# Two-layer graph attention network with gated, graph-convolution and relational feed-forward stages

A Trainium2 kernel in raw Bass, and a series of changes to it. Each change is traced through the code, then its result is given.

The kernel runs node features of 256 nodes by 768 columns through two graph attention layers of eight heads each, with feed-forward stages between and after them. SP loads weight chunks, ACT, DVE and Pool split them into high and low parts, and the PE multiplies the parts into eight named PSUM banks: heads use banks 3 to 6, the running sum over heads lives in banks 0 to 2, and bank 7 serves short-lived products. Beside the heads, edges are taken in sixteen batches of four groups: the PE makes rows in bank 7, ACT copies them to `rows`, and Pool adds them to a DRAM table by indirect DMA. Each engine runs its own instruction stream, and only counted semaphores such as `h_kept`, `h_high`, `b_rows`, `b_kept` and `w_used` order one engine's buffer use against another's.

## The inputs

The reference program's inputs, by name, type and shape:

~~~text
x: float32 [256, 768]
src: int32 [8192]
dst: int32 [8192]
edge_type_34: int32 [8192]
L0_gnn_W1: float32 [768, 6144]
L0_gnn_a_src1: float32 [8, 768]
L0_gnn_a_dst1: float32 [8, 768]
L0_gnn_b1: float32 [6144]
L0_gnn_W2: float32 [6144, 768]
L0_gnn_a_src2: float32 [1, 768]
L0_gnn_a_dst2: float32 [1, 768]
L0_gnn_b2: float32 [768]
L0_ffn_fc1_w: float32 [96, 768]
L0_ffn_fc1_b: float32 [96]
L0_ffn_fc2_w: float32 [768, 96]
L0_ffn_fc2_b: float32 [768]
L0_ffn_gate_pair: float32 [6, 2, 768]
L0_ffn_atom_in_w: float32 [5, 96, 768]
L0_ffn_atom_in_b: float32 [5, 96]
L0_ffn_atom_out_w: float32 [5, 768, 96]
L0_ffn_atom_out_b: float32 [5, 768]
L0_ffn_balance_bias: float32 [6, 2]
L1_gnn_W1: float32 [768, 6144]
L1_gnn_a_src1: float32 [8, 768]
L1_gnn_a_dst1: float32 [8, 768]
L1_gnn_b1: float32 [6144]
L1_gnn_W2: float32 [6144, 768]
L1_gnn_a_src2: float32 [1, 768]
L1_gnn_a_dst2: float32 [1, 768]
L1_gnn_b2: float32 [768]
L1_ffn_W1: float32 [512, 768]
L1_ffn_b1: float32 [512]
L1_ffn_W2: float32 [768, 512]
L1_ffn_b2: float32 [768]
L1_ffn_Wo: float32 [768, 768]
L1_ffn_bo: float32 [768]
L1_ffn_gamma: float32 [768]
L1_ffn_beta: float32 [768]
L2_gnn_W: float32 [768, 768]
L2_gnn_b: float32 [768]
L2_ffn_router_w: float32 [768, 8]
L2_ffn_router_b: float32 [8]
L2_ffn_w1: float32 [8, 768, 64]
L2_ffn_w2: float32 [8, 768, 64]
L2_ffn_w3: float32 [8, 64, 768]
L3_gnn_W_rel: float32 [34, 768, 768]
L3_gnn_W_root: float32 [768, 768]
L3_gnn_b_rgcn: float32 [768]
L3_gnn_W_gcn: float32 [768, 768]
L3_gnn_b_gcn: float32 [768]
L3_ffn_Wr: float32 [768, 8]
L3_ffn_br: float32 [8]
L3_ffn_W1: float32 [8, 768, 96]
L3_ffn_b1: float32 [8, 96]
L3_ffn_W2: float32 [8, 96, 768]
L3_ffn_b2: float32 [8, 768]
L3_ffn_ln_g: float32 [768]
L3_ffn_ln_b: float32 [768]
~~~

## The kernel

This version passes the check below. Parts that the changes do not touch are left out, as marked.

~~~python
from contextlib import ExitStack, contextmanager
import numpy as np
import concourse.bass as bass
from concourse import mybir
FP32 = mybir.dt.float32
BF16 = mybir.dt.bfloat16
FP32R = mybir.dt.float32r
INT32 = mybir.dt.int32
UINT32 = mybir.dt.uint32
ALU = mybir.AluOpType
ACT = mybir.ActivationFunctionType
AX = mybir.AxisListType
P = 128
N = 256
M = N // P
D = 768
K = D // P
E = 8192
ET = E // P
G = 4
HEADS = 8
REL = 34
HALF = D // 2
NONE = -1.0e30
LN_EPS = 1e-5
DUMP = REL * N
ROWS = DUMP + 2 * N
NCLS, ATOMS, FH = 6, 5, 96
INNER = 512
# ... lines 30 to 32 left out
    def __init__(self, eng, sem):
        self.eng, self.sem, self.base, self.n = eng, sem, 0, 0
    def __call__(self, ins):
        ins.then_inc(self.sem, 1)
        self.n += 1
        self.eng.wait_ge(self.sem, self.base + self.n)
    @contextmanager
    def loop(self, first, last, each):
        before = self.n
        with self.eng.Fori(first, last) as i:
            self.base, self.n = (i - first) * each + before, 0
            yield i
            assert self.n == each, self.n
        self.base, self.n = 0, before + (last - first) * each
def gnn_ffn_kernel(nc, t):
    ctx = ExitStack()
    with ctx:
        def sb(name, shape, dt=FP32):
            return ctx.enter_context(nc.sbuf_tensor(name, shape, dt))
        def sem(name):
            return ctx.enter_context(nc.semaphore(name))
# ... lines 54 to 129 left out
        def batches(buf):
            return buf[:, 0:G * N].bitcast(BF16).rearrange("p (a g n) -> p a g n", a=2, g=G)
        all_src, all_dst = batches(spare), batches(a_bc[:, :, :].rearrange("p a n -> p (a n)"))
        hrow = prob[0:FH + 1, 0, :]
        bank = [ctx.enter_context(nc.psum_tensor(f"bank{i}", [P, 512], FP32)) for i in range(8)]
        table = nc.dram_tensor("table", (ROWS, N), FP32, kind="Internal").ap()
# ... lines 136 to 168 left out
        def nth(c):
            return c - 1 if c < C_GAT[1] else c - 3
        NTH_GAT = (0, 18)
        SHAPES = {C_FFN0: (P, (3, 3), (ATOMS + 1) * FH), C_FFN0 + 1: (FH + 1, (3, 3), D), C_FFN1: (P, (3, 3), INNER),
                  C_FFN1 + 1: (P, (3, 1), D), C_FFN2: (P, (3, 3), INNER), C_FFN2 + 1: (P, (3, 3), INNER),
                  C_FFN2 + 2: (P, (3, 1), D), C_FFN3 + 1: (HID3 + 1, (3, 3), D), C_FFN3 + 2: (HID3 + 1, (1, 1), D)}
        WHOLE = (P, (3, 3), D)
        def used(c):
            return c + 3
        NCONST = 7
        LD_MID = {1: 16 * 3, 2: 16 * 6, 3: 16 * 11}
        def row_tiles(dram, n):
            return dram.rearrange("(k p) n -> p k n", p=n)
        def flat(ap):
            return ap.rearrange("p a b -> p (a b)")
        NODE_BANKS = [[(3, 0, 512, 0), (5, 0, 256, 512)], [(6, 0, 512, 0), (7, 0, 256, 512)]]
        SUM_BANKS = [[(0, 0, 512, 0), (2, 0, 256, 512)], [(1, 0, 512, 0), (2, 256, 512, 512)]]
        HT3 = [[flat(ap[0:HID3 + 1, 2 * j:2 * j + 2, :]) for ap in (hid_hi, hid_lo)] for j in range(3)] + \
              [[ap[0:HID3 + 1, 0, 0:512] for ap in (h_hi, h_lo)]]
        ZT = [flat(ap[0:FH + 1, 2:6, :])[:, 0:ATOMS * P] for ap in (hid_hi, hid_lo)]
        REL_A = [alpha, prob]
        REL_T = [(hid_hi, hid_lo), (xT_hi, xT_lo)]
# ... lines 191 to 196 left out
            def load(n, dram, shape=WHOLE):
                rows_, tiles, cols = shape
                for p in range(2):
                    sp.wait_ge(w_high[p], n)
                    sp.wait_ge(w_low[p], n)
                    sp.dma_start(w_in[0:rows_, p, 0:tiles[p], 0:cols],
                                 row_tiles(dram, rows_)[:, p * tiles[0]:p * tiles[0] + tiles[p], :]).then_inc(w_full[p], 16)
            def load_chunk(c, dram):
                load(nth(c), dram, SHAPES.get(c, WHOLE))
            def gat(layer):
                w1, w2, n0 = t[f"L{layer}_gnn_W1"], t[f"L{layer}_gnn_W2"], NTH_GAT[layer]
                load(n0 + 1, w1[:, 0:D])
                if layer == 0:
                    sp.wait_ge(zeroed, 1)
                    sp.dma_start(table.rearrange("(p t) n -> p t n", p=P),
                                 zrow[:, :].unsqueeze(1).to_broadcast([P, ROWS // P, N])).then_inc(cleared, 16)
                with sp.Fori(0, HEADS - 1) as h:
                    load(h * 2 + (n0 + 2), w1[:, bass.ds((h + 1) * D, D)])
                    load(h * 2 + (n0 + 3), w2[bass.ds(h * D, D), :])
                load(n0 + 2 * HEADS, w2[(HEADS - 1) * D:HEADS * D, :])
# ... lines 217 to 239 left out
        def _(pool):
# ... lines 241 to 257 left out
            pool.iota(pcol[:, :], pattern=[[0, 1]], base=DUMP, channel_multiplier=1,
                      allow_small_or_imprecise_dtypes=True).then_inc(consts, 1)
            pool.iota(iota8[:, :], pattern=[[1, 8]], base=-8, channel_multiplier=0,
                      allow_small_or_imprecise_dtypes=True).then_inc(consts, 1)
            def low(n, half, shape=WHOLE):
                rows_, tiles, cols = shape
                pool.wait_ge(w_high[1], n + 1)
                pool.tensor_tensor(w_lo[0:rows_, half, 3:3 + tiles[1], 0:cols], w_in[0:rows_, 1, 0:tiles[1], 0:cols],
                                   w_hi[0:rows_, half, 3:3 + tiles[1], 0:cols].bitcast(FP32), ALU.subtract).then_inc(w_low[1], 1)
            def low_chunk(c):
                low(nth(c), c % 2, SHAPES.get(c, WHOLE))
            def index(b):
                pool.wait_ge(e_added, b * (16 * G) + 16)
                pool.wait_ge(b_first, b + 1)
                step(pool.tensor_tensor(row_f[:, :], spill[:, bass.ds(b * G, G)], first[:, :], ALU.mult))
# ... lines 273 to 276 left out
            def add(b, g):
                pool.wait_ge(b_kept, b * 2 + (g // 2 + 1))
                pool.wait_ge(e_added, b * (16 * G) + (16 * g + 16))
                pool.sem_inc(b_turn, 1)
                pool.indirect_dma_start(
                    out=table, out_offset=bass.IndirectOffsetOnAxis(ap=row_i[:, g:g + 1], axis=0),
                    in_=rows[:, g, :], in_offset=None, compute_op=ALU.add).then_inc(e_added, 16)
            def batch(b):
                index(b)
                for g in range(G):
                    add(b, g)
            def gat(layer):
                n0, b0 = NTH_GAT[layer], layer * HEADS
                def head(h):
                    low(h * 2 + (n0 + 2), 0)
                    batch(h + (b0 - 1))
                    low(h * 2 + (n0 + 3), 1)
                for half in range(2):
                    low(n0 + 2 + half, half)
                with step.loop(1, HEADS - 1, 3) as h:
                    head(h)
                low(n0 + 2 * HEADS, 1)
                batch(HEADS - 2 + b0)
                batch(HEADS - 1 + b0)
# ... lines 301 to 304 left out
            pool.indirect_dma_start(
                out=table, out_offset=bass.IndirectOffsetOnAxis(ap=dump_i[:, :], axis=0),
                in_=zrow[:, :], in_offset=None, compute_op=ALU.add).then_inc(e_added, 16)
            gat(0)
            low_chunk(C_FFN0)
# ... lines 310 to 320 left out
        def _(pe):
            def mm(out, lhsT, rhs, start=True, stop=True, **kw):
                return pe.matmul(out, lhsT, rhs, start=start, stop=stop, **kw)
            def mm3(outs, lhsT, start, stop, **kw):
                for a in range(2):
                    for out, rhs in outs:
                        for b in range(2 - a):
                            last = mm(out, lhsT[a], rhs[b], start and a + b == 0, stop and a == 1, **kw)
                return last
            def part(hi, lo, *idx):
                return hi[idx], lo[idx]
            def weights(n):
                for p in range(2):
                    pe.wait_ge(w_low[p], n + 1)
            def chunk(c):
                weights(nth(c))
            def seed(banks):
                for b in banks:
                    last = mm(bank[b][:, :], zero[:, 0:P], zero[:, :], True, False, skip_group_check=True)
                return last
            def transposed(i):
                for m in range(M):
                    pe.wait_ge(ln_xn, 2 * i + m + 1)
                    for j in range(3):
                        for k in (2 * j, 2 * j + 1):
                            last = pe.transpose(bank[3 + j][:, (k % 2) * N + m * P:(k % 2) * N + (m + 1) * P],
                                                xn[:, m, k * P:(k + 1) * P], ident[:, :])
                        if m == M - 1:
                            last.then_inc(ln_t, 1)
                pe.wait_ge(ln_low, 3 * i + 3)
            def nodes(m, banks, lhs, rhs):
                n = len(lhs)
                for k in range(n):
                    last = mm3([(bank[b][:, c0:c1], rhs(k, o, o + c1 - c0)) for (b, c0, c1, o) in banks[m]],
                               lhs[k], k == 0, k == n - 1)
                return last
            def add(m, lhs, rhs, end=False):
                n = len(lhs)
                for k in range(n):
                    last = mm3([(bank[b][:, c0:c1], rhs(k, o, o + c1 - c0)) for (b, c0, c1, o) in SUM_BANKS[m]],
                               lhs[k], False, end and k == n - 1, skip_group_check=True)
                return last
            def node_tile(hi, lo, m, ks):
                return [(hi[:, k, m * P:(m + 1) * P], lo[:, k, m * P:(m + 1) * P]) for k in range(ks)]
            def of_w(half, rows_=P):
                return lambda k, c0, c1: (w_hi[0:rows_, half, k, c0:c1], w_lo[0:rows_, half, k, c0:c1])
            def of_h(sm, c0, c1):
                return h_hi[:, sm, c0:c1], h_lo[:, sm, c0:c1]
            def batch_keys(b):
                pe.wait_ge(b_hot, b + 1)
                for g in range(G):
                    last = mm(bank[7][:, g * P:(g + 1) * P], ones[:, :], kdiag[:, g, :])
                last.then_inc(b_key, 1)
            def batch_rows(b, j):
                pe.wait_ge(b_same, b + 1)
                if j == 1:
                    pe.wait_ge(b_kept, b * 2 + 1)
                for g in range(2):
                    last = mm(bank[7][:, g * N:(g + 1) * N], same[:, 2 * j + g, :], osrc[:, 2 * j + g, :])
                last.then_inc(b_rows, 1)
            def spread(u):
                pe.wait_ge(scored, u + 1)
                for m in range(M):
                    last = mm(bank[7][:, m * P:(m + 1) * P], scal[:, m:m + 1].to_broadcast([P, P]), ident[:, :])
                last.then_inc(src_row, 1)
            def turn(u):
                pe.wait_ge(normed, u + 1)
                for sm in range(M):
                    for m in range(M):
                        last = pe.transpose(bank[7][:, sm * N + m * P:sm * N + (m + 1) * P], alpha[:, m, sm * P:(sm + 1) * P], ident[:, :])
                last.then_inc(aT_mm, 1)
            def parts_kept(u):
                pe.wait_ge(aT_low, u + 1)
                pe.wait_ge(h_low, u + 1)
            def gat(layer):
                c0, n0, b0 = C_GAT[layer], NTH_GAT[layer], layer * HEADS
                def up(h, n, first=False):
                    weights(n)
                    for m, banks in ((0, (5, 6)), (1, (3, 4))):
                        if not first:
                            pe.wait_ge(z_kept, (h + HEADS * layer) * 3 + (-2 if m == 0 else 0))
                        if m == 1 and not first:
                            batch_rows(h + (b0 - 1), 0)
                        for k in range(K):
                            if m == 1 and k == K // 2 and not first:
                                batch_rows(h + (b0 - 1), 1)
                            last = mm3([(bank[banks[j]][:, 0:HALF], part(w_hi, w_lo, slice(0, P), 0, k, slice(j * HALF, (j + 1) * HALF)))
                                        for j in range(2)],
                                       part(xT_hi, xT_lo, slice(0, P), k, slice(m * P, (m + 1) * P)), k == 0, k == K - 1)
                        last.then_inc(*((h_mm, 1) if m == 0 else (w_used, 2 if first else 1)))
                def down(h, n, i0, i1, last_head=False):
                    for i in range(i0, i1):
                        m, k = i // K, i % K
                        if m == 0 and k % 2 == 0:
                            pe.wait_ge(hid_low, (h + HEADS * layer) * 3 + (k // 2 + 1))
                        if m == 0 and k % 3 == 0:
                            pe.wait_ge(w_low[k // 3], n + 1)
                        last = mm3([(bank[b][:, c0_:c1], of_w(1)(k, o, o + c1 - c0_)) for (b, c0_, c1, o) in SUM_BANKS[m]],
                                   part(hid_hi, hid_lo, slice(0, P), k, slice(m * P, (m + 1) * P)), False,
                                   last_head and k == K - 1, skip_group_check=True)
                    if i1 == M * K:
                        last.then_inc(w_used, 2 if last_head else 1)
                def attend(h):
                    for j, b in enumerate((5, 3, 4)):
                        for k in (2 * j, 2 * j + 1):
                            for sm in range(M):
                                last = mm3([(bank[b][:, (k % 2) * N:(k % 2 + 1) * N], part(aT_hi, aT_lo, slice(0, P), sm))],
                                           of_h(sm, k * P, (k + 1) * P), sm == 0, sm == M - 1)
                        last.then_inc(att_mm, 1)
                up(0, n0 + 1, True)
                if layer == 0:
                    pe.wait_ge(e_mask, 1)
                seed((0, 1, 2))
                spread(9 * layer)
                turn(9 * layer)
                parts_kept(9 * layer)
                attend(0)
                with pe.Fori(1, HEADS) as h:
                    batch_keys(h + (b0 - 1))
                    up(h, h * 2 + n0)
                    down(h - 1, h * 2 + (n0 + 1), 0, 3)
                    pe.wait_ge(b_kept, h * 2 + 2 * b0)
                    spread(h + 9 * layer)
                    down(h - 1, h * 2 + (n0 + 1), 3, 11)
                    turn(h + 9 * layer)
                    down(h - 1, h * 2 + (n0 + 1), 11, M * K)
                    parts_kept(h + 9 * layer)
                    attend(h)
                batch_keys(HEADS - 1 + b0)
                down(HEADS - 1, n0 + 2 * HEADS, 0, K, True)
                batch_rows(HEADS - 1 + b0, 0)
                down(HEADS - 1, n0 + 2 * HEADS, K, K + K // 2, True)
                batch_rows(HEADS - 1 + b0, 1)
                down(HEADS - 1, n0 + 2 * HEADS, K + K // 2, M * K, True)
                pe.wait_ge(b_kept, 2 * HEADS + 2 * b0)
                spread(HEADS + 9 * layer)
                turn(HEADS + 9 * layer)
                parts_kept(HEADS + 9 * layer)
                for m in range(M):
                    nodes(m, NODE_BANKS, [part(aT_hi, aT_lo, slice(0, P), sm, slice(m * P, (m + 1) * P)) for sm in range(M)],
                          of_h).then_inc(att2_mm, 1)
            pe.wait_ge(consts, NCONST)
            seed((0,)).then_inc(e_used, 2)
            transposed(0)
            with pe.Fori(0, ET // (2 * G)) as i:
                for half in range(2):
                    pe.wait_ge(e_hot, i * 2 + (half + 1))
                    for g in range(G):
                        for m in range(M):
                            last = mm(bank[0][:, m * N:(m + 1) * N], all_dst[:, half, g, m * P:(m + 1) * P], all_src[:, half, g, :],
                                      False, False, skip_group_check=True)
                    last.then_inc(e_used, 1)
            mm(bank[0][:, :], zero[:, 0:P], zero[:, :], False, True, skip_group_check=True).then_inc(e_cnt, 1)
            gat(0)
            transposed(1)
# ... lines 476 to 484 left out
            pe.wait_ge(f_dve[0], 3)
            mm(bank[5][0:FH + 1, 0:2 * NCLS], ones[0:NCLS, 0:FH + 1], flat(wdiag[:, :, :])).then_inc(f_mm[0], 1)
            pe.wait_ge(f_dve[0], 7)
            chunk(C_FFN0 + 1)
# ... lines 489 to 492 left out
            transposed(2)
            gat(1)
            transposed(3)
            def columns(count, half, hi, lo, ks, first_bank, marks):
                for c in range(count):
                    for k in range(ks):
                        last = mm3([(bank[first_bank + c // 2][:, (c % 2) * N:(c % 2 + 1) * N], part(hi, lo, slice(0, P), k))],
                                   of_w(half)(k, c * P, (c + 1) * P), k == 0, k == ks - 1)
                    if c % 2:
                        last.then_inc(marks[c // 2], 1)
            chunk(C_FFN1)
            columns(INNER // P, 0, xT_hi, xT_lo, K, 3, (f_mm[1], w_used))
            for sm in range(M):
                for m in range(M):
                    last = pe.transpose(bank[1][:, sm * N + m * P:sm * N + (m + 1) * P], cnt[:, 0, m, sm * P:(sm + 1) * P], ident[:, :])
            last.then_inc(e_cntT, 1)
            pe.wait_ge(f_dve[1], 2)
            chunk(C_FFN1 + 1)
            columns(K, 1, hid_hi, hid_lo, INNER // P, 5, (f_mm[1], f_mm[1], w_used))
            pe.wait_ge(f_dve[1], 5)
            chunk(C_FFN1 + 2)
            nodes(0, NODE_BANKS, node_tile(xT_hi, xT_lo, 0, K), of_w(0)).then_inc(f_mm[1], 1)
            nodes(1, NODE_BANKS, node_tile(xT_hi, xT_lo, 1, K), of_w(0)).then_inc(w_used, 1)
            def gcn(s, half, c):
                chunk(c)
# ... lines 518 to 524 left out
            def router(s):
                pe.wait_ge(rw_low, s - 1)
                for m in range(M):
                    for k in range(K):
                        last = mm3([(bank[6][:, m * 8:(m + 1) * 8], part(rw_hi, rw_lo, slice(0, P), slice(k * 8, (k + 1) * 8)))],
                                   part(xT_hi, xT_lo, slice(0, P), k, slice(m * P, (m + 1) * P)), k == 0, k == K - 1)
                last.then_inc(f_mm[s], 1)
# ... lines 532 to 558 left out
            def turn_rel(r, half):
                pe.wait_ge(r_norm, r + 1)
                for sm in range(M):
                    for m in range(M):
                        last = pe.transpose(bank[7][:, sm * N + m * P:sm * N + (m + 1) * P], REL_A[half][:, m, sm * P:(sm + 1) * P], ident[:, :])
                last.then_inc(r_t, 1)
            def mean(r):
                pe.wait_ge(r_tlow, r + 1)
                for j in range(3):
# ... lines 568 to 571 left out
                    last.then_inc(r_mm, 1)
            def relation(r, half, ahead=True, end=False):
                if ahead:
                    turn_rel(r + 1, 1 - half)
# ... lines 576 to 612 left out
        def _(act):
            act.dma_start(bias_bc[:, :], t["L0_gnn_b2"].partition_broadcast(P)).then_inc(ld_bias, 16)
            act.dma_start(b1c[:, 0, :], t["L0_gnn_b1"]).then_inc(ld_const, 16)
            act.dma_start(b1c[:, 1, :], t["L1_gnn_b1"]).then_inc(ld_const, 16)
            act.dma_start(bb[:, :], t["L0_ffn_balance_bias"]).then_inc(ld_const, 16)
            act.dma_start(sbias[0:FH, 0:ATOMS + 1], t["ffn0_bias"]).then_inc(ld_const, 16)
            act.dma_start(sbias[:, 6:10], t["L1_ffn_b1"]).then_inc(ld_const, 16)
            act.dma_start(sbias[:, 10:16], t["L1_ffn_b2"]).then_inc(ld_const, 16)
            def row_bc(out, dram, mark):
                act.dma_start(out, dram.partition_broadcast(P)).then_inc(mark, 16)
            def load_heads(layer, h):
                for j, a in enumerate(("a_src1", "a_dst1")):
                    row_bc(a_bc[:, j, :], t[f"L{layer}_gnn_{a}"][bass.ds(h, 1), :].rearrange("a n -> (a n)"), ld_a)
            def load_last(layer):
                for j, a in enumerate(("a_src2", "a_dst2")):
                    row_bc(a_bc[:, j, :], t[f"L{layer}_gnn_{a}"][0, :], ld_a)
            def keep(out, ps, mark, func=ACT.Copy, **kw):
                act.activation(out, ps, func, **kw).then_inc(mark, 1)
            def high(n, free, half, shape=WHOLE):
                rows_, tiles, cols = shape
                act.wait_ge(w_used, free)
                for p in range(2):
                    act.wait_ge(w_full[p], n * 16)
                    keep(w_hi[0:rows_, half, 3 * p:3 * p + tiles[p], 0:cols], w_in[0:rows_, p, 0:tiles[p], 0:cols], w_high[p])
            def high_chunk(c):
                high(nth(c), used(c - 2), c % 2, SHAPES.get(c, WHOLE))
            deviations = [0]
            def deviation(*tiles):
                for m in tiles:
                    deviations[0] += 1
                    act.wait_ge(ln_var, deviations[0])
                    keep(std[:, m:m + 1], mv[:, m, 1:2], ln_std, ACT.Sqrt, bias=LN_EPS)
            def transposed(i):
                for j in range(3):
                    act.wait_ge(ln_t, 3 * i + j + 1)
                    keep(flat(xT_hi[:, 2 * j:2 * j + 2, :]), bank[3 + j][:, :], ln_high)
            def attend(u, ahead):
                act.wait_ge(masked, u + 1)
                for m in range(M):
                    keep(prob[:, m, :], score[:, m, :], exped, ACT.Exp, bias=small[:, m:m + 1])
                ahead()
                act.wait_ge(aT_mm, u + 1)
                keep(flat(aT_hi[:, :, :]), bank[7][:, :], aT_high)
            def gat(layer, after):
                c0, n0, b0 = C_GAT[layer], NTH_GAT[layer], layer * HEADS
                def batch_rows(b, j):
                    if j == 0:
                        act.wait_ge(e_added, b * (16 * G) + 16)
                    act.wait_ge(b_rows, b * 2 + (j + 1))
                    keep(flat(rows[:, 2 * j:2 * j + 2, :]), bank[7][:, :], b_kept)
                def head(h, ahead, first_head=False, last_head=False):
                    u = h + 9 * layer
                    for m, banks in ((0, (5, 6)), (1, (3, 4))):
                        if m == 0:
                            act.wait_ge(h_mm, h + (HEADS * layer + 1))
                        else:
                            act.wait_ge(w_used, h * 2 + used(c0))
                        for out, mark in ((h_sb, h_kept), (h_hi, h_high)):
                            for j in range(2):
                                keep(out[:, m, j * HALF:(j + 1) * HALF], bank[banks[j]][:, 0:HALF], mark)
                        if m == 0 and not first_head:
                            for j in range(2):
                                batch_rows(h + (b0 - 1), j)
                    if not last_head:
                        high(h * 2 + (n0 + 2), h * 2 + (c0 + 3), 0)
                    attend(u, ahead)
                    n2 = n0 + 2 * HEADS if last_head else h * 2 + (n0 + 3)
                    if last_head:
                        high(n2, h * 2 + (c0 + 4), 1)
                    a = (h + HEADS * layer) * 3
                    for j, b in enumerate((5, 3, 4)):
                        act.wait_ge(att_mm, a + (j + 1))
                        for k in (2 * j, 2 * j + 1):
                            last = act.activation(z_b[:, k, :], bank[b][:, (k % 2) * N:(k % 2 + 1) * N], ACT.Identity,
                                                  bias=b1_head[:, k:k + 1])
                        last.then_inc(z_kept, 1)
                    for j in range(3):
                        act.wait_ge(z_neg, a + (j + 1))
                        keep(neg_b[:, 2 * j:2 * j + 2, :], neg_b[:, 2 * j:2 * j + 2, :], z_exp, ACT.Exp)
                    if not last_head:
                        high(n2, h * 2 + (c0 + 4), 1)
                    for j in range(3):
                        act.wait_ge(elu, a + (j + 1))
                        keep(hid_hi[:, 2 * j:2 * j + 2, :], neg_b[:, 2 * j:2 * j + 2, :], hid_high)
                head(0, lambda: load_heads(layer, 1), first_head=True)
                with act.Fori(1, HEADS - 1) as h:
                    head(h, lambda: load_heads(layer, h + 1))
                head(HEADS - 1, lambda: load_last(layer), last_head=True)
                for j in range(2):
                    batch_rows(HEADS - 1 + b0, j)
                act.wait_ge(w_used, used(c0 + 17))
                for m in range(M):
                    for out, mark in ((h_sb, h_kept), (h_hi, h_high)):
                        for (b, c0_, c1, o) in SUM_BANKS[m]:
                            keep(out[:, m, o:o + c1 - c0_], bank[b][:, c0_:c1], mark)
                high_chunk(c0 + 18)
                attend(HEADS + 9 * layer, after)
                high_chunk(c0 + 19)
            deviation(0, 1)
            transposed(0)
            high(1, 1, 0)
            act.wait_ge(ld_const, 16 * 6)
            act.wait_ge(e_cnt, 1)
            load_heads(0, 0)
            gat(0, lambda: load_heads(1, 0))
            act.dma_start(gp[:, :, :], t["L0_ffn_gate_pair"]).then_inc(ld_gate, 16)
            deviation(0, 1)
            transposed(1)
            row_bc(bias_bc[:, :], t["L1_gnn_b2"], ld_bias)
            act.wait_ge(f_dve[0], 1)
# ... lines 723 to 745 left out
            for c in range(INNER // P):
                act.wait_ge(*((f_mm[1], 1) if c < 2 else (w_used, used(C_FFN1))))
                for out in (z_b, hid_hi):
                    keep(out[:, c, :], bank[3 + c // 2][:, (c % 2) * N:(c % 2 + 1) * N], f_act[1], ACT.Relu,
# ... lines 750 to 755 left out
            for c in range(K):
                act.wait_ge(*((f_mm[1], 2 + c // 2) if c < 4 else (w_used, used(C_FFN1 + 1))))
                for out in (neg_b, xT_hi):
                    keep(out[:, c, :], bank[5 + c // 2][:, (c % 2) * N:(c % 2 + 1) * N], f_act[1], ACT.Identity,
# ... lines 760 to 763 left out
            def gcn(s, c):
                act.wait_ge(e_dinv, 1)
                for m in range(M):
                    act.wait_ge(*((g_mm, s + 1) if m == 0 else (w_used, used(c))))
                    for out, mark in ((h_sb, g_kept), (h_hi, g_high)):
                        for (b, c0, c1, o) in NODE_BANKS[m]:
                            keep(out[:, m, o:o + c1 - c0], bank[b][:, c0:c1], mark, scale=dinv[:, m:m + 1])
# ... lines 771 to 791 left out
            for m in range(M):
                act.wait_ge(*((f_mm[2], 4) if m == 0 else (w_used, used(C_FFN2 + 2))))
                for (b, c0, c1, o) in NODE_BANKS[m]:
                    keep(outb[:, m, o:o + c1 - c0], bank[b][:, c0:c1], f_act[2])
            deviation(0, 1)
            transposed(6)
            keep(h_hi[:, :, :], xn[:, :, :], x_high)
            act.wait_ge(e_added, 16 * ET + 16)
            def load_counts(r, half):
                act.dma_start(ct[:, half, :, :], table[bass.ds(r * N, N), :].rearrange("(m p) n -> p m n", p=P))\
                   .then_inc(ld_ct[half], 16)
# ... lines 803 to 837 left out
        def _(dve):
            step = Steps(dve, dve_step)
            add_, mul, mx = ALU.add, ALU.mult, ALU.max
            def tt(out, a, b, op):
                return dve.tensor_tensor(out, a, b, op)
            def ts(out, a, s1, op0, s2=None, op1=None):
                return dve.tensor_scalar(out, a, s1, s2, op0, op1) if op1 is not None else dve.tensor_scalar(out, a, s1, None, op0)
            def dot(out, a, b, acc, op0=mul, op1=add_):
                return dve.tensor_tensor_reduce(out=out, in0=a, in1=b, scale=1.0, scalar=0.0, op0=op0, op1=op1, accum_out=acc)
            def low_of(out, whole, high_, mark):
                tt(out, whole, high_.bitcast(FP32), ALU.subtract).then_inc(mark, 1)
            def low(n, half, shape=WHOLE):
                rows_, tiles, cols = shape
                dve.wait_ge(w_high[0], n + 1)
                low_of(w_lo[0:rows_, half, 0:tiles[0], 0:cols], w_in[0:rows_, 0, 0:tiles[0], 0:cols],
                       w_hi[0:rows_, half, 0:tiles[0], 0:cols], w_low[0])
            def low_chunk(c):
                low(nth(c), c % 2, SHAPES.get(c, WHOLE))
            moments_taken = [0]
            def moments(buf, m):
                for j in range(2):
                    last = dve.bn_stats(stats[:, m, j, :], buf[:, m, j * HALF:(j + 1) * HALF])
                step(last)
                dve.bn_aggr(mv[:, m, :], flat(stats[:, m, :, :])).then_inc(ln_var, 1)
                moments_taken[0] += 1
                dve.wait_ge(ln_std, moments_taken[0])
                step(dve.reciprocal(rstd[:, m:m + 1], std[:, m:m + 1]))
            def normalise(m):
                moments(x_sb, m)
                ts(xn[:, m, :], x_sb[:, m, :], mv[:, m, 0:1], ALU.subtract, rstd[:, m:m + 1], mul).then_inc(ln_xn, 1)
            def transposed(i):
                for j in range(3):
                    dve.wait_ge(ln_high, 3 * i + j + 1)
                    low_of(flat(xT_lo[:, 2 * j:2 * j + 2, :]), bank[3 + j][:, :], flat(xT_hi[:, 2 * j:2 * j + 2, :]), ln_low)
            def turned(i, bias=None):
                dve.wait_ge(ln_xn, 2 * i + 2)
                transposed(i)
                if bias is not None:
                    dve.wait_ge(ld_bias, 16 * (bias + 1))
                    for m in range(M):
                        last = tt(x_sb[:, m, :], x_sb[:, m, :], bias_bc[:, :], add_)
                    step(last)
            def scores(u, layer, ahead):
                dve.wait_ge(ld_a, u * 32 + 32)
                for j, m in ((0, 0), (1, 0), (0, 1), (1, 1)):
                    dve.wait_ge(h_kept, u * 4 + (2 * m + 2))
                    last = dot(junk[:, :], h_sb[:, m, :], a_bc[:, j, :], scal[:, 2 * j + m:2 * j + m + 1])
                    if (j, m) == (0, 1):
                        last.then_inc(scored, 1)
                        dve.wait_ge(scored, u + 1)
                    else:
                        step(last)
                dve.wait_ge(h_high, u * 4 + 4)
                low_of(h_lo[:, :, :], h_sb[:, :, :], h_hi[:, :, :], h_low)
                dve.wait_ge(src_row, u + 1)
                for m in range(M):
                    last = ts(score[:, m, :], bank[7][:, 0:N], scal[:, 2 + m:3 + m], add_)
                step(last)
                step(dve.scalar_tensor_tensor(flat(leaky[:, :, :]), flat(score[:, :, :]), 0.2, flat(score[:, :, :]), mul, mx))
                step(tt(flat(score[:, :, :]), flat(leaky[:, :, :]), flat(mask[:, :, :]), add_))
                dve.tensor_reduce(small[:, 0:M], score[:, :, :], AX.X, mx, negate=True).then_inc(masked, 1)
                ahead()
                for m in range(M):
                    dve.wait_ge(exped, u * 2 + m + 1)
                    last = dot(leaky[:, m, :], prob[:, m, :], cnt[:, layer, m, :], small[:, 2 + m:3 + m])
                step(last)
                if layer == 1:
                    step(ts(small[:, 2:4], small[:, 2:4], 1e-16, add_))
                step(dve.reciprocal(small[:, 4:6], small[:, 2:4]))
                for m in range(M):
                    last = ts(alpha[:, m, :], leaky[:, m, :], small[:, 4 + m:5 + m], mul)
                last.then_inc(normed, 1)
                dve.wait_ge(aT_high, u + 1)
                low_of(flat(aT_lo[:, :, :]), bank[7][:, :], flat(aT_hi[:, :, :]), aT_low)
            def batch_firsts(b):
                dve.wait_ge(b_key, b + 1)
                for g in range(G):
                    last = dve.tensor_scalar(same[:, g, :], bank[7][:, g * P:(g + 1) * P], key[:, bass.ds(b * G + g, 1)], None, ALU.is_equal)
                last.then_inc(b_same, 1)
                dve.wait_ge(b_same, b + 1)
                tt(kdiag[:, :, :], same[:, :, :], tril[:, :].unsqueeze(1).to_broadcast([P, G, P]), mul).then_inc(b_tri, 1)
                dve.wait_ge(b_tri, b + 1)
                dve.wait_ge(b_taken, b + 1)
                dve.tensor_reduce(first[:, :], kdiag[:, :, :], AX.X, mx).then_inc(b_first, 1)
            def gat(layer):
                c0, n0 = C_GAT[layer], NTH_GAT[layer]
                step(ts(flat(mask[:, :, :]), flat(cnt[:, layer, :, :]), 0.0, ALU.is_equal, NONE, mul))
                def head(h, first_head=False, last_head=False):
                    b = h + HEADS * layer
                    step(dve.tensor_copy(b1_head[:, :], b1c[:, layer, bass.ds(h * K, K)]))
                    scores(h + 9 * layer, layer, lambda: None if first_head or last_head else low(h * 2 + (n0 + 2), 0))
                    if first_head:
                        low(n0 + 2, 0)
                    for g in range(G):
                        dve.tensor_scalar(osrc[:, g, :], iota[:, :], edge_f[:, 0, bass.ds(b * G + g, 1)], None, ALU.is_equal)
                        last = dve.tensor_scalar(kdiag[:, g, :], ident[:, :], key[:, bass.ds(b * G + g, 1)], None, mul)
                    last.then_inc(b_hot, 1)
                    if last_head:
                        low(n0 + 2 * HEADS, 1)
                    a = (h + HEADS * layer) * 3
                    for j in range(3):
                        dve.wait_ge(z_kept, a + (j + 1))
                        ts(flat(neg_b[:, 2 * j:2 * j + 2, :]), flat(z_b[:, 2 * j:2 * j + 2, :]), 0.0, ALU.min).then_inc(z_neg, 1)
                    for j in range(3):
                        dve.wait_ge(z_exp, a + (j + 1))
                        dve.scalar_tensor_tensor(flat(neg_b[:, 2 * j:2 * j + 2, :]), flat(neg_b[:, 2 * j:2 * j + 2, :]), -1.0,
                                                 flat(z_b[:, 2 * j:2 * j + 2, :]), add_, mx).then_inc(elu, 1)
                    if not last_head:
                        batch_firsts(b)
                    for j in range(3):
                        dve.wait_ge(hid_high, a + (j + 1))
                        low_of(hid_lo[:, 2 * j:2 * j + 2, :], neg_b[:, 2 * j:2 * j + 2, :], hid_hi[:, 2 * j:2 * j + 2, :], hid_low)
                    if last_head:
                        batch_firsts(b)
                    else:
                        low(h * 2 + (n0 + 3), 1)
                head(0, first_head=True)
                with step.loop(1, HEADS - 1, 9 + layer) as h:
                    head(h)
                head(HEADS - 1, last_head=True)
                scores(HEADS + 9 * layer, layer, lambda: low_chunk(c0 + 18))
                low_chunk(c0 + 19)
                for m in range(M):
                    dve.wait_ge(att2_mm, 2 * layer + m + 1)
                    step(to_stream(m))
                    normalise(m)
            def to_stream(m):
                for (b, c0, c1, o) in NODE_BANKS[m]:
                    last = tt(x_sb[:, m, o:o + c1 - c0], x_sb[:, m, o:o + c1 - c0], bank[b][:, c0:c1], add_)
                return last
            dve.wait_ge(consts, NCONST)
            dve.wait_ge(ld_x, 16)
            for m in range(M):
                normalise(m)
            turned(0, bias=0)
            dve.wait_ge(ld_const, 16 * 6)
            dve.wait_ge(ld_edge, 48)
            step(dve.tensor_copy(edge_f[:, :, :], edge_i[:, :, :]))
            step(dve.scalar_tensor_tensor(key[:, :], edge_f[:, 2, :], float(N), edge_f[:, 1, :], mul, add_))
            step(ts(spill[:, :], key[:, :], -1.0, mul, pcol[:, 0:1], add_))
            with dve.Fori(0, ET // (2 * G)) as i:
                for half in range(2):
                    dve.wait_ge(e_used, i * 2 + (half + 1))
                    for g in range(G):
                        for j, out in ((0, all_src), (1, all_dst)):
                            last = dve.tensor_scalar(out[:, half, g, :], iota[:, :], edge_f[:, j, bass.ds(i * (2 * G) + (half * G + g), 1)],
                                                     None, ALU.is_equal)
                    last.then_inc(e_hot, 1)
            low(1, 0)
            dve.wait_ge(e_cnt, 1)
            for j in range(2):
                last = dve.tensor_copy(flat(cnt[:, j, :, :]), bank[0][:, :])
            step(last)
            for m in range(M):
                last = tt(cnt[:, 0, m, m * P:(m + 1) * P], cnt[:, 0, m, m * P:(m + 1) * P], ident[:, :], add_)
            last.then_inc(e_mask, 1)
            dve.wait_ge(e_mask, 1)
            gat(0)
            turned(1)
            cls = xn[0:NCLS, 0, :]
            dve.wait_ge(ld_const, 16 * 6)
            dve.wait_ge(ld_gate, 16)
            step(dot(junk[0:NCLS, :], cls, cls, gate[:, 0:1]))
            for r in range(2):
                step(dot(junk[0:NCLS, :], gp[:, r, :], gp[:, r, :], gate[:, 1 + r:2 + r]))
                last = dot(junk[0:NCLS, :], cls, gp[:, r, :], gate[:, 3 + r:4 + r])
                if r == 0:
                    step(last)
            last.then_inc(f_dve[0], 1)
            dve.wait_ge(f_act[0], 1)
# ... lines 1008 to 1048 left out
            def plus_beta():
                for m in range(M):
                    last = tt(x_sb[:, m, :], x_sb[:, m, :], beta_bc[:, :], add_)
                step(last)
# ... lines 1053 to 1078 left out
            for m in range(M):
                dve.wait_ge(*((f_mm[1], 4) if m == 0 else (w_used, used(C_FFN1 + 2))))
                step(affine_out(m, True))
                normalise(m)
            def gcn_low(s):
                for m in range(M):
                    dve.wait_ge(g_kept, 4 * s + 2 * m + 2)
                    dve.wait_ge(g_high, 4 * s + 2 * m + 2)
                    low_of(h_lo[:, m, :], h_sb[:, m, :], h_hi[:, m, :], g_low)
                dve.wait_ge(rw_high, s + 1)
                low_of(rw_lo[:, :], rw[:, :], rw_hi[:, :], rw_low)
# ... lines 1090 to 1103 left out
            def bc(ap):
                return ap.to_broadcast([P, M, 8])
            i8 = iota8[:, :].unsqueeze(1).to_broadcast([P, M, 8])
            def first_max(p, o):
                step(dve.tensor_reduce(lg[:, o, :, 0], lg[:, p, :, :], AX.X, mx))
                step(tt(lg[:, o + 1, :, :], lg[:, p, :, :], bc(lg[:, o, :, 0:1]), ALU.is_equal))
                step(tt(lg[:, o + 1, :, :], lg[:, o + 1, :, :], i8, mul))
                step(dve.tensor_reduce(lg[:, o + 2, :, 0], lg[:, o + 1, :, :], AX.X, ALU.min))
                step(tt(lg[:, o + 3, :, :], i8, bc(lg[:, o + 2, :, 0:1]), ALU.is_equal))
# ... lines 1113 to 1208 left out
def kernel(**inputs):
# ... lines 1210 to 1213 left out
    def put(name, v):
        arrays[name] = np.ascontiguousarray(v)
# ... lines 1216 to 1244 left out
    for name, v in arrays.items():
        t[name] = nc.dram_tensor(name, v.shape, mybir.dt.from_np(v.dtype), kind="ExternalInput").ap()
    t["out"] = nc.dram_tensor("out", (N, D), FP32, kind="ExternalOutput").ap()
# ... lines 1248 to 1251 left out
~~~

## The check

Each version is built for the chip and then run in the instruction-level simulator with its race detector on. The run must end, and the outputs must be finite and agree with the reference within bounds. A version can fail by a data race (a PSUM bank conflict among them), a semaphore race, a deadlock, NaN or inf, wrong values, a read of memory that it has not written, or a refusal by the build. The simulator fills memory that was never written with NaN and refuses most reads of bytes that still belong to an earlier tile.

## Change 1, to the kernel above

~~~diff
--- before.py
+++ after.py
@@ -371,12 +371,12 @@
                 for g in range(G):
                     last = mm(bank[7][:, g * P:(g + 1) * P], ones[:, :], kdiag[:, g, :])
                 last.then_inc(b_key, 1)
-            def batch_rows(b, j):
+            def batch_rows(b, j, to=7):
                 pe.wait_ge(b_same, b + 1)
-                if j == 1:
+                if j == 1 and to == 7:
                     pe.wait_ge(b_kept, b * 2 + 1)
                 for g in range(2):
-                    last = mm(bank[7][:, g * N:(g + 1) * N], same[:, 2 * j + g, :], osrc[:, 2 * j + g, :])
+                    last = mm(bank[to][:, g * N:(g + 1) * N], same[:, 2 * j + g, :], osrc[:, 2 * j + g, :])
                 last.then_inc(b_rows, 1)
             def spread(u):
                 pe.wait_ge(scored, u + 1)
@@ -428,8 +428,7 @@
                                            of_h(sm, k * P, (k + 1) * P), sm == 0, sm == M - 1)
                         last.then_inc(att_mm, 1)
                 up(0, n0 + 1, True)
-                if layer == 0:
-                    pe.wait_ge(e_mask, 1)
+                pe.wait_ge(*((e_mask, 1) if layer == 0 else (b_kept, 2 * b0)))
                 seed((0, 1, 2))
                 spread(9 * layer)
                 turn(9 * layer)
@@ -447,13 +446,12 @@
                     parts_kept(h + 9 * layer)
                     attend(h)
                 batch_keys(HEADS - 1 + b0)
-                down(HEADS - 1, n0 + 2 * HEADS, 0, K, True)
-                batch_rows(HEADS - 1 + b0, 0)
-                down(HEADS - 1, n0 + 2 * HEADS, K, K + K // 2, True)
-                batch_rows(HEADS - 1 + b0, 1)
-                down(HEADS - 1, n0 + 2 * HEADS, K + K // 2, M * K, True)
-                pe.wait_ge(b_kept, 2 * HEADS + 2 * b0)
+                down(HEADS - 1, n0 + 2 * HEADS, 0, M * K, True)
+                pe.wait_ge(b_same, HEADS + b0)
                 spread(HEADS + 9 * layer)
+                pe.wait_ge(h_high, (HEADS + 9 * layer) * 4 + 4)
+                for j in range(2):
+                    batch_rows(HEADS - 1 + b0, j, to=j)
                 turn(HEADS + 9 * layer)
                 parts_kept(HEADS + 9 * layer)
                 for m in range(M):
@@ -655,11 +653,11 @@
                 keep(flat(aT_hi[:, :, :]), bank[7][:, :], aT_high)
             def gat(layer, after):
                 c0, n0, b0 = C_GAT[layer], NTH_GAT[layer], layer * HEADS
-                def batch_rows(b, j):
+                def batch_rows(b, j, at=7):
                     if j == 0:
                         act.wait_ge(e_added, b * (16 * G) + 16)
                     act.wait_ge(b_rows, b * 2 + (j + 1))
-                    keep(flat(rows[:, 2 * j:2 * j + 2, :]), bank[7][:, :], b_kept)
+                    keep(flat(rows[:, 2 * j:2 * j + 2, :]), bank[at][:, :], b_kept)
                 def head(h, ahead, first_head=False, last_head=False):
                     u = h + 9 * layer
                     for m, banks in ((0, (5, 6)), (1, (3, 4))):
@@ -698,15 +696,15 @@
                 with act.Fori(1, HEADS - 1) as h:
                     head(h, lambda: load_heads(layer, h + 1))
                 head(HEADS - 1, lambda: load_last(layer), last_head=True)
-                for j in range(2):
-                    batch_rows(HEADS - 1 + b0, j)
+                high(nth(c0 + 18), c0 + 17, 0, SHAPES.get(c0 + 18, WHOLE))
                 act.wait_ge(w_used, used(c0 + 17))
-                for m in range(M):
-                    for out, mark in ((h_sb, h_kept), (h_hi, h_high)):
+                for out, mark in ((h_sb, h_kept), (h_hi, h_high)):
+                    for m in range(M):
                         for (b, c0_, c1, o) in SUM_BANKS[m]:
                             keep(out[:, m, o:o + c1 - c0_], bank[b][:, c0_:c1], mark)
-                high_chunk(c0 + 18)
                 attend(HEADS + 9 * layer, after)
+                for j in range(2):
+                    batch_rows(HEADS - 1 + b0, j, at=j)
                 high_chunk(c0 + 19)
             deviation(0, 1)
             transposed(0)
@@ -955,7 +953,8 @@
                 with step.loop(1, HEADS - 1, 9 + layer) as h:
                     head(h)
                 head(HEADS - 1, last_head=True)
-                scores(HEADS + 9 * layer, layer, lambda: low_chunk(c0 + 18))
+                low_chunk(c0 + 18)
+                scores(HEADS + 9 * layer, layer, lambda: None)
                 low_chunk(c0 + 19)
                 for m in range(M):
                     dve.wait_ge(att2_mm, 2 * layer + m + 1)
@@ -970,7 +969,6 @@
             for m in range(M):
                 normalise(m)
             turned(0, bias=0)
-            dve.wait_ge(ld_const, 16 * 6)
             dve.wait_ge(ld_edge, 48)
             step(dve.tensor_copy(edge_f[:, :, :], edge_i[:, :, :]))
             step(dve.scalar_tensor_tensor(key[:, :], edge_f[:, 2, :], float(N), edge_f[:, 1, :], mul, add_))
@@ -992,6 +990,7 @@
                 last = tt(cnt[:, 0, m, m * P:(m + 1) * P], cnt[:, 0, m, m * P:(m + 1) * P], ident[:, :], add_)
             last.then_inc(e_mask, 1)
             dve.wait_ge(e_mask, 1)
+            dve.wait_ge(ld_const, 16 * 6)
             gat(0)
             turned(1)
             cls = xn[0:NCLS, 0, :]
~~~

The change moves each layer's last `batch_rows` products into `bank[0]` and `bank[1]` after `spread`, has ACT copy them after `attend`, and moves the `c0 + 18` weight split and the `ld_const` wait. Two things are to be checked: whether ACT's copies to `h_sb` and `h_hi` finish before `batch_rows` overwrites those banks, and whether ACT's `b_kept` copies finish before those banks are next written.

ACT's tail reads the summed banks in two rounds of four copies: `h_sb` raising `h_kept`, then `h_hi` raising `h_high`. The PE's `spread(HEADS + 9 * layer)` waits for `scored`, which DVE raises only after `h_kept` reaches `u * 4 + 4`, so the first round is done. `pe.wait_ge(h_high, (HEADS + 9 * layer) * 4 + 4)` is 36 in layer 0: 32 from eight heads plus these four. The second round is done too, and ACT needs no `b_rows` count of the last batch to get there.

After `gat` the PE's next step is `transposed(1)` or `transposed(3)`, which waits for `ln_xn` from DVE's `normalise`. That needs a `deviation` copy whose `ln_var` follows `att2_mm`, and so `attend`'s `aT_high`; ACT reaches it only after `gat` returns. ScalarE's queue is strict FIFO by the PSUM page of the Trainium skill, so both `rows` copies come first. Layer 1's `seed` also waits for `b_kept` 16, two per batch over eight batches. DVE's first `b1c` read, in `head`, follows the moved `ld_const` wait.

Verdict: it passes the check.

Result: the version passed the check.

## Change 2, to the kernel above

~~~diff
--- before.py
+++ after.py
@@ -502,6 +502,7 @@
                         last.then_inc(marks[c // 2], 1)
             chunk(C_FFN1)
             columns(INNER // P, 0, xT_hi, xT_lo, K, 3, (f_mm[1], w_used))
+            pe.wait_ge(b_kept, 4 * HEADS)
             for sm in range(M):
                 for m in range(M):
                     last = pe.transpose(bank[1][:, sm * N + m * P:sm * N + (m + 1) * P], cnt[:, 0, m, sm * P:(sm + 1) * P], ident[:, :])
@@ -653,13 +654,13 @@
                 ahead()
                 act.wait_ge(aT_mm, u + 1)
                 keep(flat(aT_hi[:, :, :]), bank[7][:, :], aT_high)
+            def batch_rows(b, j, at=7):
+                if j == 0:
+                    act.wait_ge(e_added, b * (16 * G) + 16)
+                act.wait_ge(b_rows, b * 2 + (j + 1))
+                keep(flat(rows[:, 2 * j:2 * j + 2, :]), bank[at][:, :], b_kept)
             def gat(layer, after):
                 c0, n0, b0 = C_GAT[layer], NTH_GAT[layer], layer * HEADS
-                def batch_rows(b, j):
-                    if j == 0:
-                        act.wait_ge(e_added, b * (16 * G) + 16)
-                    act.wait_ge(b_rows, b * 2 + (j + 1))
-                    keep(flat(rows[:, 2 * j:2 * j + 2, :]), bank[7][:, :], b_kept)
                 def head(h, ahead, first_head=False, last_head=False):
                     u = h + 9 * layer
                     for m, banks in ((0, (5, 6)), (1, (3, 4))):
@@ -670,9 +671,8 @@
                         for out, mark in ((h_sb, h_kept), (h_hi, h_high)):
                             for j in range(2):
                                 keep(out[:, m, j * HALF:(j + 1) * HALF], bank[banks[j]][:, 0:HALF], mark)
-                        if m == 0 and not first_head:
-                            for j in range(2):
-                                batch_rows(h + (b0 - 1), j)
+                        if not first_head:
+                            batch_rows(h + (b0 - 1), m)
                     if not last_head:
                         high(h * 2 + (n0 + 2), h * 2 + (c0 + 3), 0)
                     attend(u, ahead)
~~~

The change has ACT take one `batch_rows` copy after each node tile of a head instead of both after the first, and adds a `b_kept` wait before the `cnt` transposes. Two things are to be checked: whether ACT's later copy of `bank[7]` leaves no circular wait among `b_kept`, `b_rows` and `w_used`, and whether `b_kept` reaches `4 * HEADS` without needing later PE work.

Take head `h` with b = `h + (b0 - 1)`. The PE raises `b_rows` to 2b+1 at the start of `up`'s second tile, behind `b_same` and the previous head's `z_kept`. ACT's copy after tile 0 then raises `b_kept` to 2b+1, which frees the PE's second `batch_rows` at `k == K // 2`. That raises `b_rows` to 2b+2, and the tile ends by raising `w_used`. ACT's second tile waits for `w_used`, so its second `b_rows` count is already there. The PE next writes `bank[7]` in `spread`, behind `pe.wait_ge(b_kept, h * 2 + 2 * b0)`, which equals 2b+2; the `down` steps before it write banks 0 and 2. Each wait looks back, and no circle forms.

`b_kept` rises twice for each of sixteen batches, to 32, which is `4 * HEADS`. The PE's own `gat(1)` waits for `2 * HEADS + 2 * b0`, also 32, before its last `spread`. The added wait therefore meets a count already reached. The hoisted function uses no name of `gat`.

Verdict: it passes the check.

Result: the version passed the check.

## Change 3, on top of change 1

~~~diff
--- before.py
+++ after.py
@@ -696,15 +696,15 @@
                 with act.Fori(1, HEADS - 1) as h:
                     head(h, lambda: load_heads(layer, h + 1))
                 head(HEADS - 1, lambda: load_last(layer), last_head=True)
-                high(nth(c0 + 18), c0 + 17, 0, SHAPES.get(c0 + 18, WHOLE))
+                for j in range(2):
+                    batch_rows(HEADS - 1 + b0, j)
                 act.wait_ge(w_used, used(c0 + 17))
-                for out, mark in ((h_sb, h_kept), (h_hi, h_high)):
-                    for m in range(M):
+                for m in range(M):
+                    for out, mark in ((h_sb, h_kept), (h_hi, h_high)):
                         for (b, c0_, c1, o) in SUM_BANKS[m]:
                             keep(out[:, m, o:o + c1 - c0_], bank[b][:, c0_:c1], mark)
+                high_chunk(c0 + 18)
                 attend(HEADS + 9 * layer, after)
-                for j in range(2):
-                    batch_rows(HEADS - 1 + b0, j, at=j)
                 high_chunk(c0 + 19)
             deviation(0, 1)
             transposed(0)
~~~

The change restores ACT's earlier tail of `gat`, with the last `batch_rows` copies first, from the default bank, while the PE side stays as it was. Two things are to be checked: whether the bank that ACT copies into `rows` is the one the PE wrote, and whether the PE can raise `b_rows` before ACT raises the `h_high` counts for the summed heads.

The PE's last products go to `bank[to]` with `to=j`, banks 0 and 1, as in the version it starts from. ACT's restored calls `batch_rows(HEADS - 1 + b0, j)` take the default `at=7`, so they would copy `bank[7]`, which never receives these rows. That is a wrong source, but the copy sits behind a `b_rows` wait, and that wait comes first.

In layer 0 the last batch is 7, so ACT waits for `b_rows` 15, while batches 0 to 6 have raised it to 14. The PE raises 15 in `batch_rows` only after `spread(8)`, which waits for `scored` 9, and after `h_high` 36. DVE raises `scored` 9 inside `scores(8)`, after `h_kept` 34 and 36; before that, its `low_chunk(c0 + 18)` waits for the `w_high` count of that chunk. Heads left `h_kept` at 32. ACT makes the remaining `h_kept` copies, and calls `high_chunk(c0 + 18)`, only after the two `batch_rows` calls where it is parked. ACT waits on the PE, the PE on DVE, and DVE on ACT, so nothing moves.

Verdict: it deadlocks.

Result: the version deadlocked.

~~~text
DeadlockException: Deadlock detected!
simulate(): machine quiescent with 24 timeline(s) still parked — deadlock:
  core 0 I-1190: parked on DeviceAcquire { device: Engine { engine: PE, component: WAIT_STAGE }, role: OTHER, parts: DeviceParts { mask: 65535, mode: 0 } }
  core 0 I-1190: parked on SemWait { wait: SyncWait { sync_type: semaphore, id: 153, ant_name: Some("scored"), wait_mode: sem_ge_imm, wait_value: Some(9), wait_reg: None }, receive_overhead_ns: 29 }
  core 0 I-1191: parked on DeviceAcquire { device: Engine { engine: PE, component: WAIT_STAGE }, role: OTHER, parts: DeviceParts { mask: 65535, mode: 0 } }
  core 0 I-1193: parked on DeviceAcquire { device: Engine { engine: PE, component: WAIT_STAGE }, role: OTHER, parts: DeviceParts { mask: 65535, mode: 0 } }
[cut]
~~~

## Change 4, to the kernel above

~~~diff
--- before.py
+++ after.py
@@ -428,8 +428,7 @@
                                            of_h(sm, k * P, (k + 1) * P), sm == 0, sm == M - 1)
                         last.then_inc(att_mm, 1)
                 up(0, n0 + 1, True)
-                if layer == 0:
-                    pe.wait_ge(e_mask, 1)
+                pe.wait_ge(*((e_mask, 1) if layer == 0 else (b_kept, 2 * b0)))
                 seed((0, 1, 2))
                 spread(9 * layer)
                 turn(9 * layer)
@@ -655,7 +654,7 @@
                 keep(flat(aT_hi[:, :, :]), bank[7][:, :], aT_high)
             def gat(layer, after):
                 c0, n0, b0 = C_GAT[layer], NTH_GAT[layer], layer * HEADS
-                def batch_rows(b, j):
+                def batch_rows(b, j, at=7):
                     if j == 0:
                         act.wait_ge(e_added, b * (16 * G) + 16)
                     act.wait_ge(b_rows, b * 2 + (j + 1))
@@ -970,7 +969,6 @@
             for m in range(M):
                 normalise(m)
             turned(0, bias=0)
-            dve.wait_ge(ld_const, 16 * 6)
             dve.wait_ge(ld_edge, 48)
             step(dve.tensor_copy(edge_f[:, :, :], edge_i[:, :, :]))
             step(dve.scalar_tensor_tensor(key[:, :], edge_f[:, 2, :], float(N), edge_f[:, 1, :], mul, add_))
@@ -992,6 +990,7 @@
                 last = tt(cnt[:, 0, m, m * P:(m + 1) * P], cnt[:, 0, m, m * P:(m + 1) * P], ident[:, :], add_)
             last.then_inc(e_mask, 1)
             dve.wait_ge(e_mask, 1)
+            dve.wait_ge(ld_const, 16 * 6)
             gat(0)
             turned(1)
             cls = xn[0:NCLS, 0, :]
~~~

The change makes the PE wait on `b_kept` before `seed` in layer 1, gives ACT's `batch_rows` an unused `at` argument, and moves DVE's `ld_const` wait to just before `gat(0)`. Two things are to be checked: whether `b_kept` reaches `2 * b0` without needing later PE work, and whether DVE reads nothing loaded under `ld_const` before the moved wait.

`b_kept` is raised by ACT's `batch_rows`, twice per batch, and layer 0 has eight batches, giving 16. In layer 1 `b0` is 8, so the new wait asks for 16. The PE's `gat(0)` holds `pe.wait_ge(b_kept, 2 * HEADS + 2 * b0)` before its last `spread`, which is also 16. The PE has passed that count long before layer 1's `seed((0, 1, 2))`, so the wait needs no later PE product. Layer 0 keeps its `e_mask` wait, and `at` is read nowhere, so ACT still copies `bank[7]`.

`ld_const` covers six loads: both halves of `b1c`, then `bb`, and three parts of `sbias`. Between the old place and the new one DVE reads `edge_i`, guarded by `ld_edge`, plus `pcol`, `iota` and `ident` behind `consts`. `low(1, 0)` reads the weight buffers behind `w_high`, and the `cnt` copies read `bank[0]` behind `e_cnt`. The first `b1c` read is `dve.tensor_copy(b1_head[:, :], b1c[:, layer, bass.ds(h * K, K)])` in `head`, inside `gat(0)`, after the moved wait for 96.

Verdict: it passes the check.

Result: the version passed the check.

## Change 5, on top of change 2

~~~diff
--- before.py
+++ after.py
@@ -671,8 +671,9 @@
                         for out, mark in ((h_sb, h_kept), (h_hi, h_high)):
                             for j in range(2):
                                 keep(out[:, m, j * HALF:(j + 1) * HALF], bank[banks[j]][:, 0:HALF], mark)
-                        if not first_head:
-                            batch_rows(h + (b0 - 1), m)
+                        if m == 0 and not first_head:
+                            for j in range(2):
+                                batch_rows(h + (b0 - 1), j)
                     if not last_head:
                         high(h * 2 + (n0 + 2), h * 2 + (c0 + 3), 0)
                     attend(u, ahead)
~~~

The change returns ACT to making both `batch_rows` copies after a head's first node tile, keeping the hoisted function and the added PE wait on `b_kept`. Two things are to be checked: whether the PE can raise both `b_rows` counts before ACT copies the second node tile, and whether `b_kept` reaches `4 * HEADS` before the `cnt` transposes without needing later PE work.

For head `h` let b = `h + (b0 - 1)`. In `up`'s second tile the PE waits for the previous head's three `z_kept` counts, which free banks 3 and 4, then issues `batch_rows(b, 0)` and raises `b_rows` to 2b+1. ACT, done with tile 0, copies `bank[7]` and raises `b_kept` to 2b+1. The PE runs three of six `k` steps and reaches its second `batch_rows`, whose wait is exactly `b * 2 + 1`; it then raises `b_rows` to 2b+2. None of these PE steps needs ACT's copies of the second node tile, so ACT's second `rows` copy completes and ACT goes on to its `w_used` wait.

Over both layers sixteen batches give `b_kept` 32, equal to `4 * HEADS`. The last two counts come from ACT's tail of layer 1, fed by the PE's `batch_rows(HEADS - 1 + b0, 0)` and `batch_rows(HEADS - 1 + b0, 1)` between the final `down` calls. The PE already waits there for `2 * HEADS + 2 * b0`, again 32, before its last `spread`. The wait before the `cnt` transposes depends on nothing behind it.

Verdict: it passes the check.

Result: the version passed the check.

## Change 6, on top of change 1

~~~diff
--- before.py
+++ after.py
@@ -449,7 +449,6 @@
                 down(HEADS - 1, n0 + 2 * HEADS, 0, M * K, True)
                 pe.wait_ge(b_same, HEADS + b0)
                 spread(HEADS + 9 * layer)
-                pe.wait_ge(h_high, (HEADS + 9 * layer) * 4 + 4)
                 for j in range(2):
                     batch_rows(HEADS - 1 + b0, j, to=j)
                 turn(HEADS + 9 * layer)
~~~

The change removes the PE's wait on `h_high` between the last `spread` of a layer and the `batch_rows` products written to `bank[0]` and `bank[1]`. Two things are to be checked: whether `same` and `osrc` are complete and unchanged while `batch_rows` reads them, and whether ACT's copies of those banks into `h_sb` and `h_hi` are ordered before the products overwrite them.

`same` and `osrc` are written by DVE: `osrc` before `b_hot`, `same` in `batch_firsts` before `b_same`. The PE waits for `b_same` at `HEADS + b0`, so both are complete. In the printed lines DVE rewrites them only in a later head, past its `att2_mm` wait, and the PE raises `att2_mm` after these products. That place holds.

ACT's summed copies run in two rounds: four into `h_sb`, then four into `h_hi`, the first of which reads `bank[0]`. With the `h_high` wait gone, the PE's only link to this tail is `spread(8)` in layer 0, which waits for `scored` 9. DVE raises that after `h_kept` 36, the fourth `h_sb` copy. Nothing there reports any `h_hi` copy.

The first `batch_rows(HEADS - 1 + b0, j, to=j)` product thus writes `bank[0]` on all 128 partitions with no order against ACT's `h_hi` read of the same bank. The Trainium skill's PSUM page says the hardware does not arbitrate such a pair, and the read can return wrong data.

Verdict: it fails with a data race.

Result: the version failed with a data race.

~~~text
PsumBankConflict: PSUM bank conflict (core 0): PE WRITE(bank0) and the earlier Activation READ(bank0) both use PSUM bank 0, partitions 0-31, and nothing orders them: the earlier instruction is Activation instruction #267 and engine PE is only synchronized with Activation instructions through #266. Two engines may not access one 2048-byte PSUM bank within the same 32-partition quadrant at the same time, reads included and whether or not their bytes overlap (here partitions 0-127 on Activation and 0-127 on PE): the bank is one single-ported RAM per partition and the hardware does not arbitrate. On trn2 the NEFF runs to completion and NRT reports TRAINIUM_NC_ERROR_TYPE_PSUM_COLLISION (NRT_EXEC_COMPLETED_WITH_ERR, code 1004), a colliding read can return corrupted data and a colliding Activation or DVE write is mostly dropped; measured for every pairing of a PE write, an Activation read or write and a DVE read or write in one block, clean across quadrants and across banks. Order the two with a semaphore wait, or put them on different banks. (neuron-cc's scheduler fences such pairs, in a pass concourse does not run; Tile serializes the accesses to each PSUM bank.)
[cut]
~~~

## Change 7, on top of change 1

~~~diff
--- before.py
+++ after.py
@@ -428,7 +428,8 @@
                                            of_h(sm, k * P, (k + 1) * P), sm == 0, sm == M - 1)
                         last.then_inc(att_mm, 1)
                 up(0, n0 + 1, True)
-                pe.wait_ge(*((e_mask, 1) if layer == 0 else (b_kept, 2 * b0)))
+                if layer == 0:
+                    pe.wait_ge(e_mask, 1)
                 seed((0, 1, 2))
                 spread(9 * layer)
                 turn(9 * layer)
~~~

The change drops the PE's `b_kept` wait before `seed((0, 1, 2))` in layer 1, leaving only the `e_mask` wait in layer 0. Two things are to be checked: whether ACT's copies of `bank[0]` and `bank[1]` into `rows` are ordered before layer 1's `seed`, and whether layer 0's `seed` stays ordered after DVE reads `bank[0]` into `cnt`.

Layer 0's last `rows` copies, of `bank[0]` and `bank[1]`, raise `b_kept` to 15 and 16. Pool's `batch(HEADS - 1 + b0)` is batch 7, and its `add` waits for `b * 2 + (g // 2 + 1)`: 15 for the first two groups, 16 for the other two. That batch ends Pool's `gat(0)`, whose last split was `low(n0 + 2 * HEADS, 1)`, chunk 16. Chunk `n` counts as `n + 1` in `w_low`, so `gat(0)` brings `w_low[1]` to 17, and higher counts come from splits issued after the wait for 16.

On the PE, layer 1 calls `up(0, n0 + 1, True)` just before `seed((0, 1, 2))`. With `n0` 18, `weights(n)` waits for `w_low[1]` at 20. The PE thus reaches `seed` only after Pool has seen `b_kept` 16, with both copies complete.

In layer 0, DVE copies `bank[0]` into `cnt` twice and takes `step(last)`, then adds `ident`, and the last addition raises `e_mask`. `pe.wait_ge(e_mask, 1)` remains ahead of that layer's `seed`, so those reads are finished.

Verdict: it passes the check.

Result: the version passed the check.
